# A change to a kernel

A Trainium2 kernel in Tile for eight cores. Each change is traced through the code before it is run; then its result is given, and at the end why.

## The inputs

From the reference program:

~~~python
kernel_name = 'mk_prb_d1_jaxref_r4_f24f47'
~~~

The reference program's inputs, by name, type and shape, before any split over the cores:

~~~text
L0_attn_x: bfloat16 [16, 1024, 256]
L0_attn_w_qkv: bfloat16 [768, 256]
L0_attn_b_qkv: bfloat16 [768]
L0_attn_w_out: bfloat16 [256, 256]
L0_attn_b_out: bfloat16 [256]
L0_ffn_base_w: bfloat16 [256, 256]
L0_ffn_base_b: bfloat16 [256]
L0_ffn_lora_A: bfloat16 [256, 8]
L0_ffn_lora_B: bfloat16 [8, 8, 256]
L0_ffn_router_w: bfloat16 [8, 256]
L0_ffn_router_b: bfloat16 [8]
~~~

## The kernel

This version passes the check below. Lines that stand in the diff are not repeated here, as marked.

~~~python
from collections import deque
import ml_dtypes
import numpy as np
import concourse.bass as bass
from concourse import mybir
F32 = mybir.dt.float32
BF = mybir.dt.bfloat16
AF = mybir.ActivationFunctionType
ALU = mybir.AluOpType
AX = mybir.AxisListType
PSUM = bass.MemoryType.PSUM
T, D, H, DH = 1024, 256, 16, 16
NBLK = T // 128
SWAP32 = [i ^ 1 for i in range(32)]
def input_shard_spec():
    return {"L0_attn_x": (("core_a", "core_b", "hbm"), None, None)}
def _rope_tables():
    inv = (1.0 / 10000.0 ** (np.arange(0, DH, 2, dtype=np.float32) / np.float32(DH))).astype(np.float32)
    ang = np.arange(T, dtype=np.float32)[None, :] * inv[:, None]
    cos, sin = np.cos(ang), np.sin(ang)
    ct = np.zeros((128, T), np.float32)
    st = np.zeros((128, T), np.float32)
    for p in range(128):
        i = (p % DH) // 2
        ct[p] = cos[i]
        st[p] = -sin[i] if p % 2 == 0 else sin[i]
    return ct.astype(ml_dtypes.bfloat16), st.astype(ml_dtypes.bfloat16)
def head_of(g, i):
    t, v = g // 2, g % 2
    return 8 * t + 2 * i + v
class K:
    pass
def kernel(tc, ins, outs):
    nc = tc.nc
    out = outs[0]
    x = ins["L0_attn_x"]
    ct_np, st_np = _rope_tables()
    ct_d = nc.inline_tensor(ct_np, name="rope_cos")
    st_d = nc.inline_tensor(st_np, name="rope_sin")
    id_d = nc.inline_tensor(np.eye(128, dtype=np.float32).astype(ml_dtypes.bfloat16), name="ident")
    msk = np.zeros((128, 2), np.float32)
    for p in range(128):
        msk[p, (p // DH) % 2] = 1.0
    mk_d = nc.inline_tensor(msk, name="headmask")
    ET = mybir.EngineType
# ... lines 46 to 52 stand in the diff
        tc.tile_pool(name="psM", bufs=1, space=PSUM) as psM,
        nc.allow_low_precision(reason="bf16 activations"),
        tc.manual_schedule(engines={ET.PE, ET.Activation, ET.DVE, ET.Pool, ET.SP}),
    ):
        xs = cp.tile([128, 16, D], BF, name="xs")
        xv = x.rearrange("b (k p) f -> p (b k) f", p=128)
        wq_raw = cp.tile([128, 6, D], BF, name="wq_raw")
        wqv = ins["L0_attn_w_qkv"].rearrange("(t p) d -> p t d", p=128)
        ident = cp.tile([128, 128], BF, name="ident")
        ct = cp.tile([128, T], BF, name="ct")
        st = cp.tile([128, T], BF, name="st")
        hm = cp.tile([128, 2], F32, name="hm")
        bqk_b = cp.tile([128, 4], BF, name="bqk_b")
        bv = cp.tile([128, D], BF, name="bv")
        br = cp.tile([128, 8], BF, name="br")
        wo_raw = cp.tile([128, 2, D], BF, name="wo_raw")
        bw_raw = cp.tile([128, 2, D], BF, name="bw_raw")
        AR = cp.tile([128, 2, 16], BF, name="AR")
# ... lines 71 to 86 stand in the diff
        nc.sync.dma_start(out=wo_raw[:], in_=ins["L0_attn_w_out"].rearrange("(t p) d -> p t d", p=128))
        nc.sync.dma_start(out=bw_raw[:], in_=ins["L0_ffn_base_w"].rearrange("(t p) d -> p t d", p=128))
        nc.sync.dma_start(out=rw_raw[:], in_=ins["L0_ffn_router_w"][:, :])
        nc.sync.dma_start(out=AR[:, :, 0:8], in_=ins["L0_ffn_lora_A"].rearrange("(k p) r -> p k r", p=128))
        nc.sync.dma_start(out=Bm_raw[:], in_=ins["L0_ffn_lora_B"].rearrange("e r d -> (e r) d"))
        nc.sync.dma_start(out=br[:], in_=ins["L0_ffn_router_b"][:].partition_broadcast(128))
        nc.sync.dma_start(out=bo2[:, 0, :], in_=ins["L0_attn_b_out"][:].unsqueeze(0))
        nc.sync.dma_start(out=bo2[:, 1, :], in_=ins["L0_ffn_base_b"][:].unsqueeze(0))
        eps = 1e-5
        half = cp.tile([128, 4], F32, name="half")
        nc.gpsimd.memset(half[:], -0.5)
        B = []
        for b in range(2):
            k = K()
            k.xnT = cp.tile([128, 2, T], BF, name=f"xnT{b}")
            k.mv = cp.tile([128, 8, 2], F32, name=f"mv{b}")
            k.rstd = cp.tile([128, 8], F32, name=f"rstd{b}")
            k.KT = [cp.tile([128, T], BF, name=f"KT{b}{t}") for t in range(2)]
# ... lines 105 to 111 stand in the diff
        every = cp.tile([128, 8, 16, D], BF, name="every")
        WT = cp.tile([128, 2, 768], BF, name="WT")
        WTs = cp.tile([128, 2, 512], BF, name="WTs")
        bqk = cp.tile([128, 4], F32, name="bqk")
        bqks = cp.tile([128, 4], F32, name="bqks")
        baseT = cp.tile([128, 2, D], BF, name="baseT")
        Wo = cp.tile([128, 4, D], BF, name="Wo")
        Bm = cp.tile([65, D], BF, name="Bm")
        wpad = cp.tile([128, 2, 4, 4, 32], BF, name="wpad")
        def ln_stats(b, js):
            k = B[b]
            for j in js:
# ... lines 124 to 161 stand in the diff
            for kt in range(2):
# ... lines 163 to 199 stand in the diff
                        lhsT=k.xnT[:, kt, 128 * j : 128 * j + 128],
                        rhs=WT[:, kt, 512:768],
                        start=kt == 0,
# ... lines 203 to 214 stand in the diff
                t, v = g // 2, g % 2
                src = wo_raw[:].rearrange("p n (t i v d) -> p n t i v d", t=2, i=4, v=2)[:, :, t, :, v, :]
                nc.gpsimd.tensor_copy(wpad[:, :, g, :, 0:16], src)
            bps = psM.tile([128, 2, 512], BF, name="M")
            for kt in range(2):
                for n in range(2):
                    nc.tensor.transpose(
                        bps[:, kt, 128 * n : 128 * n + 128], bw_raw[:, n, 128 * kt : 128 * kt + 128], ident[:]
                    )
                nc.tensor.transpose(
                    bps[:, kt, 256:264], rw_raw[:, 128 * kt : 128 * kt + 128], ident[0:8, 0:8]
                )
            nc.vector.tensor_copy(baseT[:], bps[:, :, 0:256])
            nc.vector.tensor_copy(AR[:, :, 8:16], bps[:, :, 256:264])
            yield 800
            ops = psM.tile([128, 4, D], BF, name="M")
            for g in range(4):
                for n in range(2):
                    nc.tensor.transpose(
                        ops[:, g, 128 * n : 128 * n + 128],
                        wpad[:, n, g, :, :].rearrange("p i d -> p (i d)"),
                        ident[:],
                    )
            nc.vector.tensor_copy(Wo[:], ops[:])
            yield 1100
            nc.vector.tensor_scalar(Bm[0:64, :], Bm_raw[:], 2.0, None, ALU.mult)
            nc.vector.tensor_tensor(Bm[64:65, :], bo2[:, 0, :], bo2[:, 1, :], ALU.add)
            yield 400
        def ffn(b):
            k = B[b]
            ps = psM.tile([128, 8, 16], F32, name="M")
            for j in range(8):
                for kt in range(2):
                    nc.tensor.matmul(
                        ps[:, j, :],
                        lhsT=k.xnT[:, kt, 128 * j : 128 * j + 128],
                        rhs=AR[:, kt, :],
                        start=kt == 0,
                        stop=kt == 1,
                    )
            lg = wp.tile([128, 8, 8], F32, name="lg")
            mid = wp.tile([128, 8, 8], F32, name="mid")
            nc.vector.tensor_tensor(
                lg[:], ps[:, :, 8:16], br[:].unsqueeze(1).broadcast_to([128, 8, 8]), ALU.add
            )
            nc.vector.tensor_copy(mid[:], ps[:, :, 0:8])
            mx = wp.tile([128, 8], F32, name="mx")
            nc.vector.tensor_reduce(mx[:], lg[:], AX.X, ALU.max)
            nc.vector.tensor_tensor(lg[:], lg[:], mx[:].unsqueeze(2).broadcast_to([128, 8, 8]), ALU.subtract)
            yield 800
            ge = wp.tile([128, 8, 8], F32, name="ge")
            nc.scalar.activation(ge[:], lg[:], AF.Exp)
            yield 0
            yield 1700
            sm = wp.tile([128, 8], F32, name="sm")
            nc.vector.tensor_reduce(sm[:], ge[:], AX.X, ALU.add)
            nc.vector.reciprocal(sm[:], sm[:])
            gb = wp.tile([128, 8, 8], BF, name="gb")
            nc.vector.tensor_tensor(gb[:], ge[:], sm[:].unsqueeze(2).broadcast_to([128, 8, 8]), ALU.mult)
            z = wp.tile([128, 8, 64], BF, name="z")
            nc.vector.tensor_tensor(
                z[:].rearrange("p j (e r) -> p j e r", e=8),
                gb[:].unsqueeze(3).broadcast_to([128, 8, 8, 8]),
                mid[:].unsqueeze(2).broadcast_to([128, 8, 8, 8]),
                ALU.mult,
            )
            yield 1200
            zp = psM.tile([64, 1024], BF, name="M")
            for j in range(8):
# ... lines 284 to 324 stand in the diff
                every[:, :, lo : lo + n, :],
                mine[:, lo : lo + n, :],
                remote_sem=cc.sems[si],
                repeat="R p b f -> S p R b f",
            )
            cc.wait_inc(cc.sems[si], inc, acquire=[every[:, :, lo : lo + n, :]])
        def store(lo, n, engs):
# ... lines 332 to 354 stand in the diff
                qs = max(q0, 128 * j)
                pcs.append((j, qs - q0, q0 + w - qs))
            res = []
            rest = pcs[:]
            while rest:
                first = rest.pop(0)
                cur, tot = [first], first[2]
                for p in rest[:]:
                    if tot + p[2] <= 512:
                        cur.append(p)
                        tot += p[2]
                        rest.remove(p)
                co, lst = 0, []
                for (j, qo, ww) in cur:
                    lst.append((j, qo, co, ww))
                    co += ww
                res.append(lst)
            return res
        pend = deque()
        def flush_pv(n):
            while len(pend) > n:
                pend.popleft()()
        def normalize(acc, w, OT, g):
            nb = w // 32
            t1 = wp.tile([128, 16, 32], F32, name="nt")
            nc.vector.transpose(t1[:, 0:nb, :].rearrange("p a b -> p (a b)"), acc[:, 0:w])
            rc = wp.tile([128, 16], F32, name="rc")
            nc.vector.reciprocal(rc[:, 0:nb], t1[:, 0:nb, 16])
            o = On[g % 2]
            nc.vector.tensor_tensor(
                o[:, 0:nb, 0:16],
                t1[:, 0:nb, 0:16],
                rc[:, 0:nb].unsqueeze(2).broadcast_to([128, nb, 16]),
                ALU.mult,
# ... lines 389 to 397 stand in the diff
            for ui, pieces in enumerate(spec):
                W = sum(p[3] for p in pieces)
                Ps = []
                for pr in range(2):
                    heads = (2 * pr, 2 * pr + 1)
                    s = psS.tile([128, 2, 512], F32, name="S")
                    for (j, qo, co, ww) in pieces:
                        for hi, i in enumerate(heads):
                            nc.tensor.matmul(
                                s[:, hi, co : co + ww],
                                lhsT=k.KT[t][32 * i : 32 * i + 32, 128 * j : 128 * j + 128],
                                rhs=k.Q[t][v][32 * i : 32 * i + 32, q0 + qo : q0 + qo + ww],
                                start=True,
                                stop=True,
                                tile_position=(32 * i, 0),
                            )
                    P = ppool.tile([128, 2, 512], BF, name="P")
                    nc.scalar.activation(P[:, :, 0:W], s[:, :, 0:W], AF.Exp, scale=0.25)
                    for (j, qo, co, ww) in pieces:
                        if 128 * j >= q0:
                            nc.gpsimd.affine_select(
                                P[:, :, co : co + 128],
                                P[:, :, co : co + 128],
                                pattern=[[0, 2], [1, 128]],
                                compare_op=ALU.is_ge,
                                fill=0.0,
                                base=0,
                                channel_multiplier=-1,
                            )
                    Ps.append(P)
                def pv(ui=ui, pieces=pieces, Ps=Ps):
                    if ui == 0:
                        accbox.append(psA.tile([128, 512], F32, name="A"))
                    acc = accbox[0]
                    for pi, (j, qo, co, ww) in enumerate(pieces):
                        for i in range(4):
                            h = head_of(g, i)
                            nc.tensor.matmul(
                                acc[32 * i : 32 * i + 32, qo : qo + ww],
                                lhsT=k.V[:, j, h, :],
                                rhs=Ps[i // 2][:, i % 2, co : co + ww],
                                start=ui == 0 and pi == 0,
                                stop=ui == nun - 1 and pi == len(pieces) - 1,
                                tile_position=(0, 32 * i),
                                skip_group_check=True,
# ... lines 443 to 467 stand in the diff
            nc.scalar.copy(two(WT), two(wps))
            sv = two(wps).rearrange("p k s (a two) -> p k s a two", two=2)
            dv = two(WTs).rearrange("p k s (a two) -> p k s a two", two=2)
# ... lines 471 to 578 stand in the diff
~~~

## The check

Each version is built for the chip and then run in the instruction-level simulator with its race detector on. The run must end, and the outputs must be finite and agree with the reference within bounds. A version can fail by a data race, a semaphore race, a deadlock, NaN or inf, wrong values, a read of memory that it has not written, or a refusal by the build. The simulator fills memory that was never written with NaN and refuses most reads of bytes that still belong to an earlier tile. Tile gives a tile its slot at its first write; tiles of one tag take their slots in the order in which the code first writes them, while other ready work may be reordered; a deadlock over slots is found when the kernel is built. The race detector takes semaphore waits and drains, with what follows from them, as order. Queue order serves between TensorE's matmuls and transposes, except in the row-tile case below; on another engine it does not order a compute instruction's write after an earlier compute instruction's read, whatever the distance. It also counts as data races, when nothing orders them, two engines on one PSUM bank and 32-partition quadrant, reads included; two matmuls from different row tiles of one tiling mode into one bank and quadrant; and two Pool instructions in which different Q7 cores both read or both write the same 16 partitions, the cores being counted from each operand's start partition. A wait on an engine's compute instruction covers its earlier compute instructions. Most reads of SBUF or PSUM bytes last written under another tensor's name are refused, padding included.

## Change 1, to the kernel above

~~~diff
--- before.py
+++ after.py
@@ -46,7 +46,7 @@
     with (
         tc.tile_pool(name="const", bufs=1) as cp,
         tc.tile_pool(name="work", bufs=2) as wp,
-        tc.tile_pool(name="prp", bufs=5) as prp,
+        tc.tile_pool(name="prp", bufs=3) as prp,
         tc.tile_pool(name="pp", bufs=7) as ppool,
         tc.tile_pool(name="psS", bufs=3, space=PSUM) as psS,
         tc.tile_pool(name="psA", bufs=1, space=PSUM) as psA,
@@ -71,16 +71,21 @@
         rw_raw = cp.tile([8, D], BF, name="rw_raw")
         Bm_raw = cp.tile([64, D], BF, name="Bm_raw")
         bo2 = cp.tile([1, 2, D], BF, name="bo2")
-        nc.sync.dma_start(out=xs[:, 0:4, :], in_=xv[:, 0:4, :])
-        nc.scalar.dma_start(out=wq_raw[:], in_=wqv)
-        nc.sync.dma_start(out=ident[:], in_=id_d[:, :])
+        nc.gpsimd.memset(ident[:], 1.0)
+        nc.gpsimd.affine_select(
+            ident[:], ident[:], pattern=[[1, 128]], compare_op=ALU.is_equal, fill=0.0, base=0, channel_multiplier=-1
+        )
+        nc.sync.dma_start(out=xs[:, 0:2, :], in_=xv[:, 0:2, :])
+        nc.scalar.dma_start(out=wq_raw[:, 0:4, :], in_=wqv[:, 0:4, :])
+        nc.sync.dma_start(out=ct[:], in_=ct_d[:, :])
         with nc.allow_non_contiguous_dma(reason="tiny bias"):
             nc.scalar.dma_start(
                 out=bqk_b[:], in_=ins["L0_attn_b_qkv"][0:512].rearrange("(t p) -> p t", p=128)
             )
-        nc.sync.dma_start(out=ct[:], in_=ct_d[:, :])
+        nc.sync.dma_start(out=st[:], in_=st_d[:, :])
         nc.scalar.dma_start(out=hm[:], in_=mk_d[:, :])
-        nc.sync.dma_start(out=st[:], in_=st_d[:, :])
+        nc.sync.dma_start(out=xs[:, 2:4, :], in_=xv[:, 2:4, :])
+        nc.sync.dma_start(out=wq_raw[:, 4:6, :], in_=wqv[:, 4:6, :])
         nc.sync.dma_start(out=bv[:], in_=ins["L0_attn_b_qkv"][512:768].partition_broadcast(128))
         for c in range(1, 4):
             nc.sync.dma_start(out=xs[:, 4 * c : 4 * c + 4, :], in_=xv[:, 4 * c : 4 * c + 4, :])
@@ -105,7 +110,7 @@
             k.Q = [[cp.tile([128, T], BF, name=f"Q{b}{t}{v}") for v in range(2)] for t in range(2)]
             k.V = cp.tile([128, 8, H, 32], BF, name=f"V{b}")
             k.zT = cp.tile([65, T], BF, name=f"zT{b}")
-            k.pre = [None] * 4
+            k.pre = [None] * 2
             B.append(k)
         On = [cp.tile([128, 16, 32], BF, name=f"On{i}") for i in range(2)]
         mine = cp.tile([128, 16, D], BF, name="mine")
@@ -124,38 +129,40 @@
                 stt = wp.tile([128, 6], F32, name="bn")
                 nc.vector.bn_stats(stt[:], xs[:, 8 * b + j, :])
                 nc.vector.bn_aggr(k.mv[:, j, :], stt[:])
-        def ln_rstd(b, c):
+        def ln_rstd(b, j0, n):
             k = B[b]
             vs = wp.tile([128, 4], F32, name="vs")
-            nc.gpsimd.tensor_scalar(vs[:], k.mv[:, 4 * c : 4 * c + 4, 1], eps, None, ALU.add)
-            nc.gpsimd.tensor_tensor(k.rstd[:, 4 * c : 4 * c + 4], vs[:], half[:], ALU.pow)
+            nc.gpsimd.tensor_scalar(vs[:, 0:n], k.mv[:, j0 : j0 + n, 1], eps, None, ALU.add)
+            nc.gpsimd.tensor_tensor(k.rstd[:, j0 : j0 + n], vs[:, 0:n], half[:, 0:n], ALU.pow)
         def ln_apply(b, j, o):
             k = B[b]
             nc.vector.tensor_scalar(
                 o, xs[:, 8 * b + j, :], k.mv[:, j, 0:1], k.rstd[:, j : j + 1], ALU.subtract, ALU.mult
             )
-        def xn_transpose(ps, xn, js):
-            for j in js:
-                for kt in range(2):
-                    nc.tensor.transpose(
-                        ps[:, kt, 128 * j : 128 * j + 128], xn[:, j, 128 * kt : 128 * kt + 128], ident[:]
-                    )
-        def ln_chunk(b, c):
+        def ln_seg(b, j0, n):
             k = B[b]
             xn = wp.tile([128, 4, D], BF, name="xn")
-            ln_stats(b, range(4 * c, 4 * c + 2))
-            yield 800
-            ln_stats(b, range(4 * c + 2, 4 * c + 4))
-            ln_rstd(b, c)
-            yield 800
-            for j in range(4):
-                ln_apply(b, 4 * c + j, xn[:, j, :])
-            yield 800
-            ps = psM.tile([128, 2, 512], BF, name="M")
-            xn_transpose(ps, xn, range(4))
-            nc.vector.tensor_copy(k.xnT[:, :, 512 * c : 512 * c + 512], ps[:])
-            yield 1100
-        def qk_mm(b, c, t, isk, swapped, p):
+            ln_stats(b, range(j0, j0 + n // 2))
+            yield 200 * n
+            ln_stats(b, range(j0 + n // 2, j0 + n))
+            ln_rstd(b, j0, n)
+            yield 200 * n
+            for j in range(n):
+                ln_apply(b, j0 + j, xn[:, j, :])
+            yield 260 * n
+            for j1 in range(0, n, 2):
+                ps = psM.tile([128, 2, 512], BF, name="M")
+                for j in range(2):
+                    for kt in range(2):
+                        nc.tensor.transpose(
+                            ps[:, kt, 128 * j : 128 * j + 128],
+                            xn[:, j1 + j, 128 * kt : 128 * kt + 128],
+                            ident[:],
+                        )
+                a = 128 * (j0 + j1)
+                nc.vector.tensor_copy(k.xnT[:, :, a : a + 256], ps[:, :, 0:256])
+                yield 600
+        def qk_mm(b, j0, n, t, isk, swapped, p):
             k = B[b]
             col = 128 * t + (256 if isk else 0)
             w = WTs if swapped else WT
@@ -163,37 +170,40 @@
                 nc.tensor.matmul(
                     p,
                     lhsT=w[:, kt, col : col + 128],
-                    rhs=k.xnT[:, kt, 512 * c : 512 * c + 512],
+                    rhs=k.xnT[:, kt, 128 * j0 : 128 * (j0 + n)],
                     start=kt == 0,
                     stop=kt == 1,
                 )
-        def qk_chunk(b, c, t, isk):
+        def qk_seg(b, j0, n, t, isk):
             k = B[b]
             bi = (2 if isk else 0) + t
-            sl = slice(512 * c, 512 * c + 512)
+            sl = slice(128 * j0, 128 * (j0 + n))
+            w = 128 * n
             p1 = psM.tile([128, 512], F32, name="M")
-            qk_mm(b, c, t, isk, False, p1[:])
+            qk_mm(b, j0, n, t, isk, False, p1[:, 0:w])
             t1 = wp.tile([128, 512], BF, name="t1")
-            nc.vector.scalar_tensor_tensor(t1[:], p1[:], bqk[:, bi : bi + 1], ct[:, sl], ALU.add, ALU.mult)
-            yield 680
+            nc.vector.scalar_tensor_tensor(
+                t1[:, 0:w], p1[:, 0:w], bqk[:, bi : bi + 1], ct[:, sl], ALU.add, ALU.mult
+            )
+            yield 200 * n
             p2 = psM.tile([128, 512], F32, name="M")
-            qk_mm(b, c, t, isk, True, p2[:])
+            qk_mm(b, j0, n, t, isk, True, p2[:, 0:w])
             t2 = wp.tile([128, 512], BF, name="t2")
-            nc.vector.scalar_tensor_tensor(t2[:], p2[:], bqks[:, bi : bi + 1], st[:, sl], ALU.add, ALU.mult)
+            nc.vector.scalar_tensor_tensor(
+                t2[:, 0:w], p2[:, 0:w], bqks[:, bi : bi + 1], st[:, sl], ALU.add, ALU.mult
+            )
             if isk:
-                nc.vector.tensor_tensor(k.KT[t][:, sl], t1[:], t2[:], ALU.add)
-                yield 1000
+                nc.vector.tensor_tensor(k.KT[t][:, sl], t1[:, 0:w], t2[:, 0:w], ALU.add)
             else:
-                nc.vector.tensor_tensor(t1[:], t1[:], t2[:], ALU.add)
-                yield 1000
+                nc.vector.tensor_tensor(t1[:, 0:w], t1[:, 0:w], t2[:, 0:w], ALU.add)
                 for v in range(2):
-                    nc.vector.tensor_scalar(k.Q[t][v][:, sl], t1[:], hm[:, v : v + 1], None, ALU.mult)
-                yield 540
-        def v_pair(b, j2):
+                    nc.gpsimd.tensor_scalar(k.Q[t][v][:, sl], t1[:, 0:w], hm[:, v : v + 1], None, ALU.mult)
+            yield 260 * n
+        def v_pair(b, j0):
             k = B[b]
             ps = psM.tile([128, 2, D], F32, name="M")
             for jj in range(2):
-                j = 2 * j2 + jj
+                j = j0 + jj
                 for kt in range(2):
                     nc.tensor.matmul(
                         ps[:, jj, :],
@@ -203,12 +213,12 @@
                         stop=kt == 1,
                     )
             nc.vector.tensor_tensor(
-                k.V[:, 2 * j2 : 2 * j2 + 2, :, 0:16],
+                k.V[:, j0 : j0 + 2, :, 0:16],
                 ps[:].rearrange("p j (h d) -> p j h d", h=H),
                 bv[:].rearrange("p (h d) -> p h d", h=H).unsqueeze(1).broadcast_to([128, 2, H, DH]),
                 ALU.add,
             )
-            yield 620
+            yield 750
         def prep_rest():
             nc.gpsimd.memset(wpad[:], 0.0)
             for g in range(4):
@@ -284,41 +294,32 @@
                 nc.tensor.transpose(zp[:, 128 * j : 128 * j + 128], z[:, j, :], ident[:])
             nc.vector.tensor_copy(k.zT[0:64, :], zp[:])
             yield 1100
-            for j2 in range(4):
-                ps = psM.tile([128, 2, D], F32, name="M")
-                for jj in range(2):
-                    j = 2 * j2 + jj
-                    tk = slice(128 * j, 128 * j + 128)
-                    for kt in range(2):
-                        nc.tensor.matmul(
-                            ps[:, jj, :], lhsT=k.xnT[:, kt, tk], rhs=baseT[:, kt, :], start=kt == 0, stop=False
-                        )
-                    nc.tensor.matmul(ps[:, jj, :], lhsT=k.zT[:, tk], rhs=Bm[:], start=False, stop=True)
-                k.pre[j2] = prp.tile([128, 2, D], F32, name="pre")
-                nc.vector.tensor_tensor(
-                    k.pre[j2][:], ps[:], xs[:, 8 * b + 2 * j2 : 8 * b + 2 * j2 + 2, :], ALU.add
+            for j in range(8):
+                ps = psM.tile([128, D], F32, name="M")
+                tk = slice(128 * j, 128 * j + 128)
+                for kt in range(2):
+                    nc.tensor.matmul(
+                        ps[:], lhsT=k.xnT[:, kt, tk], rhs=baseT[:, kt, :], start=kt == 0, stop=False
+                    )
+                nc.tensor.matmul(ps[:], lhsT=k.zT[:, tk], rhs=Bm[:], start=False, stop=True)
+                if j % 4 == 0:
+                    k.pre[j // 4] = prp.tile([128, 4, D], F32, name="pre")
+                nc.vector.tensor_tensor(k.pre[j // 4][:, j % 4, :], ps[:], xs[:, 8 * b + j, :], ALU.add)
+                yield 600
+        def oproj(b, q0, OT, j):
+            k = B[b]
+            ps = psM.tile([128, D], F32, name="M")
+            off = 128 * j - q0
+            for g in range(4):
+                nc.tensor.matmul(
+                    ps[:],
+                    lhsT=OT[g][:, off : off + 128],
+                    rhs=Wo[:, g, :],
+                    start=g == 0,
+                    stop=g == 3,
                 )
-                yield 640
-        def oproj(b, q0, OT, j0, n):
-            k = B[b]
-            ps = psM.tile([128, 2, D], F32, name="M")
-            for jj in range(n):
-                off = 128 * (j0 + jj) - q0
-                for g in range(4):
-                    nc.tensor.matmul(
-                        ps[:, jj, :],
-                        lhsT=OT[g][:, off : off + 128],
-                        rhs=Wo[:, g, :],
-                        start=g == 0,
-                        stop=g == 3,
-                    )
-            for jj in range(n):
-                pass
-            o = j0 % 2
-            nc.vector.tensor_tensor(
-                mine[:, 8 * b + j0 : 8 * b + j0 + n, :], ps[:, 0:n, :], k.pre[j0 // 2][:, o : o + n, :], ALU.add
-            )
-            yield 640
+            nc.vector.tensor_tensor(mine[:, 8 * b + j, :], ps[:], k.pre[j // 4][:, j % 4, :], ALU.add)
+            yield 700
         ov = out.rearrange("(r b) (k p) f -> p r (b k) f", b=2, p=128)
         def send(cc, si, lo, n):
             inc = cc.remote_dma_broadcast_einops(
@@ -332,23 +333,49 @@
             for r in range(8):
                 engs[r % len(engs)].dma_start(out=ov[:, r, lo : lo + n, :], in_=every[:, r, lo : lo + n, :])
         misc = deque()
+        done = set()
         budget = [0.0]
+        def add(key, cost, gen):
+            misc.append([key, cost, gen])
+        def step():
+            try:
+                return next(misc[0][2])
+            except StopIteration:
+                done.add(misc.popleft()[0])
+                return 0
         def pump(amount):
-            budget[0] = min(budget[0] + amount, 2500.0)
+            budget[0] = min(budget[0] + amount, 1500.0)
             while misc and budget[0] > 0:
-                try:
-                    budget[0] -= next(misc[0])
-                except StopIteration:
-                    misc.popleft()
-        def pump_all():
-            while misc:
-                try:
-                    next(misc[0])
-                except StopIteration:
-                    misc.popleft()
+                budget[0] -= step()
+        def need(keys):
+            while misc and any(m[0] in keys for m in misc):
+                step()
         def drain(gen):
             for _ in gen:
                 pass
+        def load():
+            return sum(m[1] for m in misc)
+        SEGS = [[(0, 2), (2, 2), (4, 4)], [(0, 4), (4, 4)]]
+        def add_seg(b, j0, n, what):
+            for it in what:
+                if it == "ln":
+                    add(("ln", b, j0), 660 * n + 300 * n, ln_seg(b, j0, n))
+                elif it[0] == "v":
+                    for jj in range(0, n, 2):
+                        add(("v", b, j0), 750, v_pair(b, j0 + jj))
+                else:
+                    t = int(it[1])
+                    add((it[0], b, j0, t), 460 * n, qk_seg(b, j0, n, t, it[0] == "k"))
+        def keys_s(b, q0, w, t):
+            r = []
+            for j0, n in SEGS[b]:
+                if 128 * j0 < q0 + w:
+                    r.append(("k", b, j0, t))
+                    if 128 * (j0 + n) > q0:
+                        r.append(("q", b, j0, t))
+            return r
+        def keys_v(b, jmax):
+            return [("v", b, j0) for j0, n in SEGS[b] if j0 <= jmax]
         def units(q0, w):
             pcs = []
             for j in range((q0 + w) // 128):
@@ -389,9 +416,10 @@
             )
             OT[g] = wp.tile([128, 512], BF, name=f"OT{g}")
             nc.vector.transpose(OT[g][:, 0:w], o[:, 0:nb, :].rearrange("p a b -> p (a b)"))
-        def group(b, q0, w, g, rate, OT, after=None):
+        def group(b, q0, w, g, rate, OT):
             k = B[b]
             t, v = g // 2, g % 2
+            need(keys_s(b, q0, w, t))
             spec = units(q0, w)
             accbox = []
             nun = len(spec)
@@ -443,25 +471,30 @@
                             )
                     if ui == nun - 1:
                         normalize(acc, w, OT, g)
-                        if after is not None:
-                            after(g)
+                pv.norm = ui == nun - 1
+                pv.v = keys_v(b, max(p[0] for p in pieces))
                 pend.append(pv)
                 r = rate * W / 512.0
-                pump(r / 2)
+                if len(pend) > 2:
+                    need(pend[0].v)
+                    if not pend[0].norm:
+                        pump(r / 2)
+                        r = r / 2
                 flush_pv(2)
-                pump(r / 2)
+                pump(r)
         k0 = B[0]
-        ln_stats(0, range(4))
-        ln_rstd(0, 0)
+        ln_stats(0, range(2))
+        ln_rstd(0, 0, 2)
         xn = wp.tile([128, 4, D], BF, name="xn")
-        for j in range(4):
+        for j in range(2):
             ln_apply(0, j, xn[:, j, :])
         wps = psS.tile([128, 2, 1024], BF, name="S")
-        for t in (0, 2, 1, 3, 4, 5):
-            for kt in range(2):
-                nc.tensor.transpose(
-                    wps[:, kt, 128 * t : 128 * t + 128], wq_raw[:, t, 128 * kt : 128 * kt + 128], ident[:]
-                )
+        def wt_transpose(ts):
+            for t in ts:
+                for kt in range(2):
+                    nc.tensor.transpose(
+                        wps[:, kt, 128 * t : 128 * t + 128], wq_raw[:, t, 128 * kt : 128 * kt + 128], ident[:]
+                    )
         def wt_evac(t):
             def two(ap):
                 return ap[:, :, 0:512].rearrange("p k (s c) -> p k s c", s=2)[:, :, :, 128 * t : 128 * t + 128]
@@ -471,108 +504,116 @@
             for kt in range(2):
                 nc.scalar.copy(dv[:, kt, :, :, 0], sv[:, kt, :, :, 1])
                 nc.scalar.copy(dv[:, kt, :, :, 1], sv[:, kt, :, :, 0])
+        wt_transpose((0, 2, 1, 3))
         wt_evac(0)
         nc.gpsimd.tensor_copy(bqk[:], bqk_b[:])
         nc.vector.stream_shuffle(bqks[:], bqk[:], SWAP32)
-        nc.gpsimd.memset(k0.V[:, 0:4, :, 16:32], 1.0)
+        nc.gpsimd.memset(k0.V[:, 0:2, :, 16:32], 1.0)
+        xp = [psM.tile([128, 512], BF, name="M"), psA.tile([128, 512], BF, name="A")]
+        for j in range(2):
+            for kt in range(2):
+                nc.tensor.transpose(
+                    xp[kt][:, 128 * j : 128 * j + 128], xn[:, j, 128 * kt : 128 * kt + 128], ident[:]
+                )
+        nc.vector.tensor_copy(k0.xnT[:, 0, 0:256], xp[0][:, 0:256])
+        nc.scalar.copy(k0.xnT[:, 1, 0:256], xp[1][:, 0:256])
+        s1 = psS.tile([128, 2, 512], F32, name="S")
+        s2 = psS.tile([128, 2, 512], F32, name="S")
+        a1 = psA.tile([128, 512], F32, name="A")
+        a2 = psM.tile([128, 512], F32, name="M")
+        pq = (s1[:, 0, 0:256], s2[:, 0, 0:256])
+        pk = (a1[:, 0:256], a2[:, 0:256])
+        for isk, (p1, p2) in ((False, pq), (True, pk)):
+            qk_mm(0, 0, 2, 0, isk, False, p1)
+            qk_mm(0, 0, 2, 0, isk, True, p2)
+        for isk, (p1, p2) in ((False, pq), (True, pk)):
+            bi = 2 if isk else 0
+            t1 = wp.tile([128, 512], BF, name="t1")
+            t2 = wp.tile([128, 512], BF, name="t2")
+            nc.vector.scalar_tensor_tensor(
+                t1[:, 0:256], p1, bqk[:, bi : bi + 1], ct[:, 0:256], ALU.add, ALU.mult
+            )
+            nc.scalar.activation(t2[:, 0:256], p2, AF.Identity, bias=bqks[:, bi : bi + 1])
+            nc.vector.tensor_tensor(t2[:, 0:256], t2[:, 0:256], st[:, 0:256], ALU.mult)
+            if isk:
+                nc.vector.tensor_tensor(k0.KT[0][:, 0:256], t1[:, 0:256], t2[:, 0:256], ALU.add)
+            else:
+                nc.vector.tensor_tensor(t1[:, 0:256], t1[:, 0:256], t2[:, 0:256], ALU.add)
+                for v in range(2):
+                    nc.gpsimd.tensor_scalar(
+                        k0.Q[0][v][:, 0:256], t1[:, 0:256], hm[:, v : v + 1], None, ALU.mult
+                    )
+        wt_evac(1)
+        wt_transpose((4, 5))
+        nc.scalar.copy(WT[:, :, 512:768], wps[:, :, 512:768])
         for o in On:
             nc.gpsimd.memset(o[:], 0.0)
-        xps = psM.tile([128, 2, 512], BF, name="M")
-        xn_transpose(xps, xn, range(4))
-        nc.vector.tensor_copy(k0.xnT[:, 0, 0:512], xps[:, 0, :])
-        nc.scalar.copy(k0.xnT[:, 1, 0:512], xps[:, 1, :])
-        def qk_fast(t):
-            sq = psS.tile([128, 2, 512], F32, name="S")
-            sk = psS.tile([128, 2, 512], F32, name="S")
-            for isk, s in ((False, sq), (True, sk)):
-                bi = (2 if isk else 0) + t
-                qk_mm(0, 0, t, isk, False, s[:, 0, :])
-                qk_mm(0, 0, t, isk, True, s[:, 1, :])
-                t1 = wp.tile([128, 512], BF, name="t1")
-                t2 = wp.tile([128, 512], BF, name="t2")
-                nc.vector.scalar_tensor_tensor(
-                    t1[:], s[:, 0, :], bqk[:, bi : bi + 1], ct[:, 0:512], ALU.add, ALU.mult
-                )
-                nc.scalar.activation(t2[:], s[:, 1, :], AF.Identity, bias=bqks[:, bi : bi + 1])
-                nc.vector.tensor_tensor(t2[:], t2[:], st[:, 0:512], ALU.mult)
-                if isk:
-                    nc.vector.tensor_tensor(k0.KT[t][:, 0:512], t1[:], t2[:], ALU.add)
-                else:
-                    nc.vector.tensor_tensor(t1[:], t1[:], t2[:], ALU.add)
-                    nc.scalar.activation(k0.Q[t][0][:, 0:512], t1[:], AF.Copy, scale=hm[:, 0:1])
-                    nc.vector.tensor_scalar(k0.Q[t][1][:, 0:512], t1[:], hm[:, 1:2], None, ALU.mult)
-        qk_fast(0)
-        wt_evac(1)
-        nc.scalar.copy(WT[:, :, 512:768], wps[:, :, 512:768])
+        nc.gpsimd.memset(k0.V[:, 2:8, :, 16:32], 1.0)
         with tc.collective(replica_groups=[list(range(8))], shared_outs=[every[:]], sems=5) as cc:
-            def run_chunk(b, q0, w, rate, OT, after=None, hook=None):
+            def ndu(q0, w):
+                return sum(sum(p[3] for p in u) for u in units(q0, w)) / 512.0 * 4
+            def run_chunk(b, q0, w, OT, extra=0, hook=None):
+                rate = (load() + extra) / ndu(q0, w)
                 for g in range(4):
-                    group(b, q0, w, g, rate, OT, after)
+                    group(b, q0, w, g, rate, OT)
                     if hook is not None:
                         hook(g)
-            OTs = [{} for _ in range(5)]
-            misc.append(v_pair(0, 0))
-            misc.append(v_pair(0, 1))
-            misc.append(qk_chunk(0, 0, 1, True))
-            misc.append(qk_chunk(0, 0, 1, False))
-            misc.append(ln_chunk(0, 1))
-            misc.append(qk_chunk(0, 1, 0, True))
-            misc.append(qk_chunk(0, 1, 0, False))
-            misc.append(v_pair(0, 2))
-            misc.append(v_pair(0, 3))
-            misc.append(qk_chunk(0, 1, 1, True))
-            misc.append(qk_chunk(0, 1, 1, False))
-            nc.gpsimd.memset(k0.V[:, 4:8, :, 16:32], 1.0)
-            run_chunk(0, 0, 512, 1400, OTs[0])
-            pump_all()
+            def send_item(key, si, lo, n):
+                def gen():
+                    yield 2500
+                    send(cc, si, lo, n)
+                    store(lo, n, [nc.sync])
+                    yield 0
+                add(key, 2500, gen())
+            OTs = [{} for _ in range(6)]
+            add_seg(0, 0, 2, ["v", "k1", "q1"])
+            add_seg(0, 2, 2, ["ln", "k0", "q0", "v"])
+            run_chunk(0, 0, 256, OTs[0])
+            add_seg(0, 2, 2, ["k1", "q1"])
+            add_seg(0, 4, 4, ["ln", "k0", "q0"])
+            run_chunk(0, 256, 256, OTs[1])
             for b in range(2):
                 nc.gpsimd.memset(B[b].zT[64:65, :], 1.0)
             nc.gpsimd.memset(B[1].V[:, :, :, 16:32], 1.0)
-            misc.append(prep_rest())
-            misc.append(ln_chunk(1, 0))
-            misc.append(ln_chunk(1, 1))
-            misc.append(ffn(0))
-            def hook0(g):
-                if g == 0:
-                    for j2 in range(2):
-                        misc.append(oproj(0, 0, OTs[0], 2 * j2, 2))
-                    for c in range(2):
-                        for t in range(2):
-                            misc.append(qk_chunk(1, c, t, True))
-                            misc.append(qk_chunk(1, c, t, False))
-                    for j2 in range(4):
-                        misc.append(v_pair(1, j2))
-            run_chunk(0, 512, 512, 1250, OTs[1], hook=hook0)
-            pump_all()
-            send(cc, 0, 0, 4)
-            store(0, 4, [nc.sync])
+            add_seg(0, 4, 4, ["v", "k1", "q1"])
+            add_seg(1, 0, 4, ["ln"])
+            add_seg(1, 4, 4, ["ln", "k0", "q0", "v"])
+            add_seg(1, 0, 4, ["k0", "v"])
+            add("prep", 2300, prep_rest())
+            add(("ffn", 0), 11000, ffn(0))
+            run_chunk(0, 512, 512, OTs[2], extra=-5000)
+            add_seg(1, 0, 4, ["k1"])
+            add_seg(1, 4, 4, ["k1", "q1"])
+            for j in range(2):
+                add(("o", 0, j), 700, oproj(0, 0, OTs[0], j))
+            for j in range(2, 4):
+                add(("o", 0, j), 700, oproj(0, 256, OTs[1], j))
+            send_item(("s", 0), 0, 0, 4)
             def hook1(g):
                 if g == 0:
-                    for j2 in range(2):
-                        misc.append(oproj(0, 512, OTs[1], 4 + 2 * j2, 2))
-                    misc.append(ffn(1))
-                if g == 1:
-                    send(cc, 1, 4, 4)
-                    store(4, 4, [nc.sync])
-            run_chunk(1, 512, 512, 1000, OTs[2], hook=hook1)
-            pump_all()
+                    for j in range(4, 8):
+                        add(("o", 0, j), 700, oproj(0, 512, OTs[2], j))
+                    send_item(("s", 1), 1, 4, 4)
+                    add(("ffn", 1), 11000, ffn(1))
+                    add_seg(1, 0, 4, ["q0", "q1"])
+            run_chunk(1, 512, 512, OTs[3], extra=19000, hook=hook1)
             def hook2(g):
                 if g == 0:
-                    for j2 in range(2):
-                        misc.append(oproj(1, 512, OTs[2], 4 + 2 * j2, 2))
+                    for j in range(4, 8):
+                        add(("o", 1, j), 700, oproj(1, 512, OTs[3], j))
+                    send_item(("s", 2), 2, 12, 4)
+            run_chunk(1, 0, 384, OTs[4], extra=5300, hook=hook2)
+            def hook3(g):
+                if g == 0:
+                    need([m[0] for m in misc])
                 if g == 2:
-                    send(cc, 2, 12, 4)
-                    store(12, 4, [nc.sync])
-            run_chunk(1, 0, 384, 800, OTs[3], hook=hook2)
-            pump_all()
-            def hook3(g):
-                if g == 2:
-                    for j0, n in ((0, 2), (2, 1)):
-                        drain(oproj(1, 0, OTs[3], j0, n))
+                    for j in range(3):
+                        drain(oproj(1, 0, OTs[4], j))
+                if g == 3:
                     send(cc, 3, 8, 3)
                     store(8, 3, [nc.sync])
-            run_chunk(1, 384, 128, 800, OTs[4], hook=hook3)
+            run_chunk(1, 384, 128, OTs[5], hook=hook3)
             flush_pv(0)
-            drain(oproj(1, 384, OTs[4], 3, 1))
+            drain(oproj(1, 384, OTs[5], 3))
             send(cc, 4, 11, 1)
             store(11, 1, [nc.sync, nc.scalar])
~~~

### Trace

Step 1. Inventory of the hunks, in order.
- `prp` goes from 5 buffers to 3. `wp` (bufs=2) stays, and so do the PSUM pools: psS 3, psA 1, psM 1.
- Loads: `ident` is now built on Pool. `xs`, `wq_raw`, `ct` and `st` are split or reordered.
- `k.pre` has two entries instead of four.
- `ln_chunk`/`qk_chunk` become `ln_seg`/`qk_seg` over (j0, n). Their Q mask moves to Pool. `v_pair` takes j0.
- `ffn` ends with eight one-bank-or-less `M` tiles and `pre` tiles [128,4,D]. `oproj` handles one j.
- `misc` holds [key, cost, generator]. `need` runs the queue until the named keys are gone, and both `pump_all` and `after` disappear.
- `group` calls `need`; `pv` carries `norm` and `v`.
- Prologue: 256 columns, tiles `xp`, `s1`, `s2`, `a1`, `a2`; wps transposes in two parts.
- Main order: batch 0 runs three chunks (256, 256, 512), batch 1 runs 512, 384, 128. `OTs` has six entries, and `oproj` items are queued at new places.

Step 2. `ident`. Memset 1.0, then `affine_select` with `ALU.is_equal`, channel multiplier -1 and pattern [1,128], keeps 1 where column minus partition is 0. That is the identity. Both are Pool instructions on SBUF under one tile name, so Tile orders memset, select and the transposes. Are all slices loaded? `xs` 0:2, 2:4, then 4:8 to 12:16; `wq_raw` 0:4 and 4:6. All are covered.

Step 3. PSUM sizes. S tiles are 128 x 2 x 512 x 4 B = 4 KiB, two banks, three of them: 6 banks. A and M take one each: 8 in all. `wps` at [2,1024] bf16 is 4 KiB and fits S; `xp` tiles are 1 KiB and fit M and A.

Step 4. Prologue slots. S: `wps`, `s1`, `s2` fill three slots. Does anything wait on `wps` in a circle? Its last accesses, `wt_evac(1)`, `wt_transpose((4, 5))` and the copy to `WT[:, :, 512:768]`, all come before the first `group`, so the fourth S tile only waits for `s1`, `s2` or `wps` readers that precede it. A: `xp[1]` is read by `nc.scalar.copy`, then `a1` follows. M: `xp[0]`, then `a2`. PE issues qk_mm for Q first, then K, and the evacuations follow in the same order. No circle here.

Step 5. Written before read. k0.xnT columns 0:256 are written in the prologue. Chunk 0 t=0 reads KT/Q columns 0:256, from the prologue. For t=1, `need(keys_s(0,0,256,1))` gives ("k",0,0,1) and ("q",0,0,1), both in `misc`. Chunk 1 needs ("k",0,2,t) and ("q",0,2,t); t=0 was queued before chunk 0 and t=1 before chunk 1. Chunk (1,512) needs the k segments of both halves and q of (4,4): queued. q of (1,0,4) is queued in `hook1`, before chunk (1,0,384). V keys go through `need(pend[0].v)` or were consumed earlier in FIFO order.

Step 6. Pool Q mask. `nc.gpsimd.tensor_scalar` reads SBUF `t1` and a [P,1] `hm`, and writes SBUF; no PSUM operand, so the Trainium skill's PSUM rule that Pool cannot touch PSUM is kept. Each core stays in its own 16 partitions.

Step 7. `pre`. Four tiles in all, three slots. The fourth, from `ffn(1)` at j=4, needs the first, read by `oproj(0, ..., j)` for j 0..3. Those items are queued before `hook1` queues `ffn(1)`, and `misc` is FIFO, so the reads are issued first. This one holds.

Step 8. `OT`. The line is `OT[g] = wp.tile([128, 512], BF, name=f"OT{g}")` in a pool with bufs=2, so each of the tags OT0..OT3 has two slots. The tile is first written by `nc.vector.transpose(OT[g][:, 0:w], ...)` in `normalize`, and its last reader is a matmul in `oproj`, `lhsT=OT[g][:, off : off + 128]`. Running tag OT0:
- chunk (0,0,256) writes OTs[0][0]: slot 0;
- chunk (0,256,256) writes OTs[1][0]: slot 1;
- chunk (0,512,512) writes OTs[2][0]: it needs slot 0 back.

When are OTs[0]'s readers issued? `add(("o", 0, j), 700, oproj(0, 0, OTs[0], j))` stands after `run_chunk(0, 512, 512, OTs[2], extra=-5000)` returns. The generator body runs only when stepped, so no `oproj` matmul exists in the stream until then. No hook is passed to that chunk. In the earlier version `hook0` queued `oproj(0, 0, OTs[0], ...)` during the second chunk and `pump_all()` ended it, so the third chunk found a released slot.

Step 9. Is OTs[2][0] really written inside chunk 2? `units(512, 512)` has pieces of 512 for j=0..4 and 384, 256, 128 for j=5..7. Packing gives five full units, 384+128, and 256: 7 units per group. `flush_pv(2)` leaves two pending, so group 0's unit 6 runs when group 1's unit 1 has been appended. Its `normalize` writes OTs[2][0] there, long before `run_chunk` returns.

Step 10. Does this close into a cycle? `tc.manual_schedule` names PE, Activation, DVE, Pool and SP, so each of these queues is taken to keep the code's order.
- DVE: the transpose into OTs[2][0] waits for the release of OTs[0][0], that is, for the `oproj(0, 0, OTs[0], 0)` and j=1 matmuls.
- PE: these matmuls come after the PV matmuls of groups 1, 2 and most of 3 in chunk 2.
- Those PV matmuls need acc tiles of tag A, one slot. Group 1's acc can take it, since group 0's acc is read by the DVE transpose to `t1`, ahead of the blocked write. Group 2's acc needs group 1's `normalize` to read acc, and that stands behind the blocked transpose on DVE.

So DVE waits for PE, and PE for DVE. DVE is strict FIFO by the Trainium skill's TensorE page, which lets only LDWEIGHTS be pulled ahead on PE, never MATMULs. Nothing breaks the circle.

Step 11. Could something issue the reads earlier? `need` and `pump` only step what is in `misc`, and `("o", ...)` is absent then. Could OT tiles share more slots? `wp` is `bufs=2` in a context line of the first hunk, and the name OT{g} is per g, not per chunk. Hoisting `oproj` across hundreds of PE instructions would go against the manual order.

Step 12. Later chunks. OTs[3] would need OTs[1], whose `oproj` items are queued before `run_chunk(1, 512, ...)` but behind other work. That is secondary.

Step 13. Remaining places. `pre` grows from 5 x 2 KiB to 3 x 4 KiB, only 2 KiB; the total is not formed here. `drain(oproj(...))` in `hook3` runs after `need` emptied `misc` at g=0. The five sends use semaphores 0..4 once each.

Step 14. Weighing. The slot cycle on OT0 is certain under the code's order and is met while the kernel is built; no printed access gives an earlier refusal, race or unwritten read. The forecast is a deadlock over the two OT slots, with three chunks' outputs live before the first output projection is issued.

Verdict before the run: it deadlocks (chance of passing: 8 in 100).

### Result

The version deadlocked.

~~~text
concourse.bass_interp.DeadlockException: Deadlock detected!
Tile OT0_998 (needed by I-999, InstStreamTranspose from kernel.py::418) is waiting for a slot of tag 'OT0' (without tag= or offset=, a tile's tag is its name) of pool 'work' (bufs=2); all of that tag's slots are held by OT0_377, OT0_609.
If the tiles on a line above must be live at the same time, raise bufs= for their tag or give some of them another tag.
Core 0, ins I-1002, InstBNStats from kernel.py::130 deadlocked waiting for instruction I-999, InstStreamTranspose from kernel.py::418 to start in instruction I-1002
Core 0, ins I-1003, InstBNStatsAggregate from kernel.py::131 deadlocked waiting for instruction I-1002, InstBNStats from kernel.py::130 to complete in instruction I-1003
Core 0, ins I-1005, InstBNStats from kernel.py::130 deadlocked waiting for instruction I-1003, InstBNStatsAggregate from kernel.py::131 to start in instruction I-1005
Core 0, ins I-1005, InstBNStats from kernel.py::130 deadlocked waiting for instruction I-1002, InstBNStats from kernel.py::130 to start in instruction I-1005
Core 0, ins I-1006, InstBNStatsAggregate from kernel.py::131 deadlocked waiting for instruction I-1005, InstBNStats from kernel.py::130 to complete in instruction I-1006
Core 0, ins I-1018, InstBNStats from kernel.py::130 deadlocked waiting for instruction I-1006, InstBNStatsAggregate from kernel.py::131 to start in instruction I-1018
Core 0, ins I-1018, InstBNStats from kernel.py::130 deadlocked waiting for instruction I-1005, InstBNStats from kernel.py::130 to start in instruction I-1018
Core 0, ins I-1021, InstBNStats from kernel.py::130 deadlo
~~~

## Trying a fix

Steps 8 to 10 found it: `OT0_998` is chunk three's OT0 tile, `OT0_377` and `OT0_609` those of the two 256-column chunks. One 512-column tile can serve both. Step 12's later reuse needs `("o", 0, 3)` finished before chunk four normalizes.

~~~diff
--- before.py
+++ after.py
@@ -415,6 +415,8 @@
                 ALU.mult,
             )
-            OT[g] = wp.tile([128, 512], BF, name=f"OT{g}")
-            nc.vector.transpose(OT[g][:, 0:w], o[:, 0:nb, :].rearrange("p a b -> p (a b)"))
+            c = 256 if g in OT else 0
+            if c == 0:
+                OT[g] = wp.tile([128, 512], BF, name=f"OT{g}")
+            nc.vector.transpose(OT[g][:, c : c + w], o[:, 0:nb, :].rearrange("p a b -> p (a b)"))
         def group(b, q0, w, g, rate, OT):
             k = B[b]
@@ -572,5 +574,5 @@
             add_seg(0, 2, 2, ["k1", "q1"])
             add_seg(0, 4, 4, ["ln", "k0", "q0"])
-            run_chunk(0, 256, 256, OTs[1])
+            run_chunk(0, 256, 256, OTs[0])
             for b in range(2):
                 nc.gpsimd.memset(B[b].zT[64:65, :], 1.0)
@@ -588,8 +590,9 @@
                 add(("o", 0, j), 700, oproj(0, 0, OTs[0], j))
             for j in range(2, 4):
-                add(("o", 0, j), 700, oproj(0, 256, OTs[1], j))
+                add(("o", 0, j), 700, oproj(0, 0, OTs[0], j))
             send_item(("s", 0), 0, 0, 4)
             def hook1(g):
                 if g == 0:
+                    need([("o", 0, 3)])
                     for j in range(4, 8):
                         add(("o", 0, j), 700, oproj(0, 512, OTs[2], j))
~~~

The first two chunks fill the two halves of one tile, so chunk three takes the second slot. `hook1(0)` runs while group 0's normalization is still pending and issues the first four projections before that slot is rewritten. Later reuses follow projections forced by `need`. No SBUF is added. A fault of the prologue, hidden by the deadlock, is the remaining risk; a pass is more likely than not. Chance of passing: 77 in 100.

The patched version passed the check.

The run confirms that sharing one 512-column tile between the two 256-column chunks, with `need([("o", 0, 3)])`, removes the deadlock for the simulator's check; the patched version was not run on a chip. It cures the slot shortage and keeps the three-chunk split. The `need` line can give up paced interleaving of the queued work, and its necessity is not proven.

## Why change 1 failed

A tile takes its slot at its first write, by the check's text, and gives it up after its last reader. With two slots per OT tag, the readers of the first or of the second tile must be able to finish without anything that stands behind the third tile's first write on DVE. Here those `oproj` matmuls come after the third chunk's other PE work, which itself needs DVE work behind that write. In the first kernel `hook0` queued `oproj` during the second chunk and `pump_all()` finished it before the third.

On a chip. The build stops while the instructions are being ordered, so no program exists and nothing reaches a chip.

The trace in hindsight. Step 8 decided it, by filling the two OT0 slots and noticing that no `oproj` is issued before the third chunk ends. Step 9's recount holds: five 512-wide units, then 384+128, then 256, seven in all, with `normalize` of group 0 run after group 1's unit 1 is appended.

Step 10 rested on an assumption, that each queue in `tc.manual_schedule` keeps the code's order; the message supports it for DVE, since BNStats waits for I-999 to start. Its closing edge through tag A is not in the printed part of the message. Step 13 left the space total open; the patched version keeps the `pre` tiles and adds no buffer, so its pass settles that doubt. Step 12's later reuse completes in the patched version, where the first two chunks share a tile and `hook1` calls `need` first.

To carry over. When a change splits a chunk or postpones the consumer of a rotating tile, count the tiles of each tag first written before the oldest tile's last reader is issued in the code's order. Where that count exceeds `bufs`, check whether that reader needs, directly or through another engine, work that stands behind the blocked write.
